# A change to a kernel

A Trainium2 kernel in raw Bass. Each change is traced through the code before it is run; then its result is given, and at the end why.

## The inputs

From the reference program:

~~~python
kernel_name = 'mk_seq_postln_d2_jaxref_r4_e9c903'
~~~

The reference program's inputs, by name, type and shape:

~~~text
L0_attn_x: float32 [8, 512, 256]
L0_attn_Wqkv: float32 [256, 768]
L0_attn_Wproj: float32 [256, 256]
L0_attn_bproj: float32 [256]
L0_attn_alpha: float32 [16]
L0_attn_beta: float32 [16]
L0_attn_gamma: float32 [16]
L0_attn_A: float32 [4, 32, 32]
L0_attn_Wphi1: float32 [4, 32, 16]
L0_attn_bphi1: float32 [4, 16]
L0_attn_Wphi2: float32 [4, 16, 4]
L0_attn_bphi2: float32 [4, 4]
L0_attn_Wpsi1: float32 [4, 32, 32]
L0_attn_bpsi1: float32 [4, 32]
L0_attn_ln_g: float32 [4, 32]
L0_attn_ln_b: float32 [4, 32]
L0_attn_Wpsi2: float32 [4, 32, 4]
L0_attn_bpsi2: float32 [4, 4]
L0_attn_mixing: float32 [4]
L0_attn_temp_scale: float32 []
L0_ffn_slot_query: float32 [1, 16, 256]
L0_ffn_d_Wq: float32 [256, 256]
L0_ffn_d_Wk: float32 [256, 256]
L0_ffn_d_Wv: float32 [256, 256]
L0_ffn_d_Wo: float32 [256, 256]
L0_ffn_d_bq: float32 [256]
L0_ffn_d_bk: float32 [256]
L0_ffn_d_bv: float32 [256]
L0_ffn_d_bo: float32 [256]
L0_ffn_c_Wq: float32 [256, 256]
L0_ffn_c_Wk: float32 [256, 256]
L0_ffn_c_Wv: float32 [256, 256]
L0_ffn_c_Wo: float32 [256, 256]
L0_ffn_c_bq: float32 [256]
L0_ffn_c_bk: float32 [256]
L0_ffn_c_bv: float32 [256]
L0_ffn_c_bo: float32 [256]
L0_ffn_e_ln_g: float32 [16, 256]
L0_ffn_e_ln_b: float32 [16, 256]
L0_ffn_e_W1: float32 [16, 256, 1024]
L0_ffn_e_b1: float32 [16, 1024]
L0_ffn_e_Wg: float32 [16, 256, 1024]
L0_ffn_e_bg: float32 [16, 1024]
L0_ffn_e_W2: float32 [16, 1024, 256]
L0_ffn_e_b2: float32 [16, 256]
L1_attn_Wq: float32 [256, 256]
L1_attn_Wk: float32 [256, 256]
L1_attn_Wv: float32 [256, 256]
L1_attn_Wo: float32 [256, 256]
L1_attn_gn_weight: float32 [256]
L1_attn_gn_bias: float32 [256]
L1_ffn_wqkv: float32 [2, 256, 1536]
L1_ffn_q_scale: float32 [2, 64]
L1_ffn_k_scale: float32 [2, 64]
L1_ffn_wo: float32 [2, 512, 256]
L1_ffn_ln_g: float32 [2, 256]
L1_ffn_ln_b: float32 [2, 256]
L1_ffn_w1: float32 [2, 256, 1364]
L1_ffn_b1: float32 [2, 1364]
L1_ffn_w2: float32 [2, 682, 256]
L1_ffn_b2: float32 [2, 256]
~~~

## The kernel

This version passes the check below. Parts that the changes do not touch are left out, as marked.

~~~python
import concourse.bass as bass
from concourse import mybir
from contextlib import ExitStack
F32 = mybir.dt.float32
BF16 = mybir.dt.bfloat16
ACT = mybir.ActivationFunctionType
ALU = mybir.AluOpType
AX = mybir.AxisListType
P = 128
SEQS, TOKENS, CH = 8, 512, 256
TILES = TOKENS // P
CHUNKS = CH // P
EPS = 1e-5
def split(ap, *sizes):
    names = "abcd"[:len(sizes)]
    return ap.rearrange(f"p ({' '.join(names)}) -> p {' '.join(names)}", **dict(zip(names, sizes)))
def spread(ap, shape):
    while len(ap.shape) < len(shape):
        ap = ap.unsqueeze(len(ap.shape))
    return ap.to_broadcast(list(shape))
def repeated(ap, count):
    return ap.unsqueeze(1).to_broadcast([ap.shape[0], count] + list(ap.shape[1:]))
# ... lines 23 to 25 left out
    def wait_ge(self, sem, value):
        if isinstance(sem, str):
            value += self.continues.get(sem, ("", 0))[1] if value else 0
            sem = self.s[sem]
        if value > self.seen.get(id(sem), 0):
            self.seen[id(sem)] = value
            self.e.wait_ge(sem, value)
class Chain:
    def __init__(self, sem):
        self.sem, self.n = sem, 0
    def up(self):
        self.n += 1
        return self.sem
class Ring:
    def __init__(self, banks, uses, counts):
        self.banks, self.place, self.uses, self.counts = banks, {u: n for n, u in enumerate(uses)}, uses, counts
    def bank(self, use):
        return self.banks[self.place[use] % len(self.banks)]
    def emptied(self, use):
        n = self.place[use] - len(self.banks)
        if n < 0:
            return None
        kind, unit, index = self.uses[n]
        name, per, first, step = self.counts[kind]
        return name, unit * per + index // step + first
class Columns:
    def __init__(self, arena, at, end):
        self.arena, self.at, self.end = arena, at, end
    def take(self, n):
        at = self.at
        self.at += -(-n // 16) * 16
        assert self.at <= self.end, (self.at, self.end)
        return self.arena[:, at:at + n]
UNITS, UNIT, HALF, HD1, H1 = 32, 4, 8, 16, 16
STACK, ROWS = 96, 8
LAG = 2
def tasks1():
    at = {(u, t): [] for u in range(-LAG, UNITS) for t in range(TILES)}
# ... lines 64 to 89 left out
    for n, step in enumerate(((3, 0), (3, 2), (3, 3))):
# ... lines 91 to 94 left out
MISC = ("qk", "v", "shift", "gate", "slot", "proj", "turn0", "turn1")
class Block1:
# ... lines 97 to 100 left out
    def layout1(self):
# ... lines 102 to 107 left out
        self.ex = [split(r.take(UNIT * TOKENS), UNIT, TOKENS) for _ in range(3)]
        values.append(r.take(TILES * H1 * 32))
        self.values = [split(v, TILES, H1, 32) for v in values]
        self.stack = [r.take(2 * UNIT * TOKENS // 2) for _ in range(4)]
# ... lines 112 to 124 left out
        r.at = here
        g = r.take(16 + 9 * P)
        self.wqk = split(r.take(1024), CHUNKS, H1, 2 * HD1)
# ... lines 128 to 134 stand in the diff
        self.stacks_dram = nc.dram_tensor("stacks", (2 * SEQS, 2, STACK, HALF * TOKENS), BF16).ap()
        self.shift_dram = nc.dram_tensor("shifts", (UNITS, ROWS * UNIT, TOKENS), BF16).ap()
        self.dens_dram = nc.dram_tensor("dens", (SEQS, 2, UNIT, 4 * TOKENS), F32).ap()
        self.at1 = tasks1()
        uses = [x for x in EARLY1 if x[0] in MISC]
        for u in range(-LAG, UNITS):
            for t in range(TILES):
# ... lines 142 to 155 stand in the diff
            self.tensor1_task(e, w, *task)
        before = None
        for u, t in self.steps1():
            for j in range(UNIT):
                n = u + LAG
                if n < UNITS:
                    k = (n * TILES + t) * UNIT + j
                    stack = split(self.stack[n % 4].bitcast(BF16), 2, UNIT, TOKENS)
                    w.wait_ge("a_fetch%d" % (n % 4), 32 * (n // 4 + 1))
                    if k >= 3:
                        w.wait_ge("a_m", k - 2)
                    e.matmul(self.psum[:, k % 3], stack[0:STACK, 0, j, t * P:(t + 1) * P], stack[0:STACK, 1, j, :],
                             start=True, stop=True).then_inc(s["a_max"], 1)
                if u >= 0:
# ... lines 170 to 178 stand in the diff
            before = (u, t) if u >= 0 else None
            if t == 1 and 0 <= u + 1 < UNITS:
# ... lines 181 to 184 left out
        for kind, unit, index in TAIL:
# ... lines 186 to 189 left out
    def tensor1_values(self, e, w, u, t):
        s, b, g, k = self.s, u // 4, u % 4, u * TILES + t
        ex, v, bank = self.ex[k % 3], self.values[b % 2], self.psum[:, 5 + u % 2]
        w.wait_ge("a_e", 4 * k + 4)
        w.wait_ge("a_vr", 4 * b + 4)
        if t == 0 and u >= 2:
            w.wait_ge("a_out", u - 1)
        for j in range(UNIT):
            i = e.matmul(bank[32 * j:32 * j + 32, :], v[:, t, 4 * g + j, :], ex[:, j], start=t == 0, stop=t == TILES - 1, skip_group_check=True)
        i.then_inc(s["a_av"], 1)
    def tensor1_task(self, e, w, kind, unit, index):
# ... lines 201 to 208 stand in the diff
            w.wait_ge(("s_blk", "s_met", "s_con")[emptied[1]], 1)
        elif emptied:
            w.wait_ge(*emptied)
# ... lines 212 to 259 left out
    def tensor1_gate(self, e, w, k, bank):
        s, S = self.s, self.S
# ... lines 262 to 284 left out
        elif k == 8:
            terms, place = split(psi2, 4, 4, SEQS), split(S("spread16"), 4, P)
# ... lines 287 to 289 left out
    def scalar1(self, e, w):
        s = self.s
        for task in EARLY1:
            self.scalar1_task(e, w, *task)
        for u, t in self.steps1():
            if u >= 0:
                ex = self.ex[(u * TILES + t) % 3]
                for j in range(UNIT):
                    k = (u * TILES + t) * UNIT + j
# ... lines 299 to 305 stand in the diff
                if n >= 2:
                    w.wait_ge("a_sho%d" % (n % 2), 16 * (n // 2))
                e.activation(self.rows16[n % 2][0:ROWS * UNIT], self.psum[0:ROWS * UNIT, 7], ACT.Copy).then_inc(s["a_rows"], 1)
            for task in self.at1[u, t]:
                self.scalar1_task(e, w, *task)
        for kind, unit, index in TAIL:
            if kind == "s":
                self.scalar2_slot(e, w, unit)
# ... lines 314 to 320 stand in the diff
            if n >= 6:
# ... lines 322 to 325 left out
            if index == 0:
                w.wait_ge("a_setup", 1)
                e.activation(whole, bank, ACT.Copy, scale=self.alpha[:, unit % 2:unit % 2 + 1]).then_inc(s["a_whole"], 1)
            else:
                e.activation(whole, bank, ACT.Copy).then_inc(s["a_whole"], 1)
        elif kind == "v":
# ... lines 332 to 335 left out
            e.activation(self.values[unit % 2][:, index, :, 0:HD1], split(bank[:, 0:CH], H1, HD1), ACT.Copy).then_inc(s["a_vr"], 1)
# ... lines 337 to 364 left out
        s, S = self.s, self.S
        own = self.own1 = Chain(s["a_dve"])
# ... lines 367 to 369 left out
        for task in EARLY1[:2]:
            self.vector1_task(e, w, *task)
        self.vector1_setup(e, w)
        for task in EARLY1[2:]:
            self.vector1_task(e, w, *task)
        before = None
# ... lines 376 to 382 left out
                    e.tensor_reduce(mx[:, t, j:j + 1], self.psum[:, k % 3], AX.X, ALU.max, negate=True).then_inc(s["a_m"], 1)
# ... lines 384 to 391 left out
        for kind, unit, index in TAIL:
# ... lines 393 to 397 left out
        s, S, own = self.s, self.S, self.own1
# ... lines 399 to 413 left out
    def vector1_aside(self, e, w, u):
# ... lines 415 to 418 left out
        e.tensor_copy(self.sums[b % 2][:, g * TOKENS:(g + 1) * TOKENS], self.psum[:, 5 + u % 2]).then_inc(s["a_out"], 1)
    def vector1_shift(self, e, w, n):
        s, own, g = self.s, self.own1, n % 4
        mx, rest = (split(self.maxima[n % 2][:, at:at + 16], TILES, UNIT) for at in (0, 16))
        out = self.shift16[g]
        w.wait_ge("a_m", 16 * (n + 1))
        e.tensor_tensor(mx, mx, repeated(self.S("a_beta")[:, 4 * g:4 * g + 4], TILES), ALU.subtract).then_inc(own.up(), 1)
# ... lines 426 to 430 left out
        e.tensor_tensor(rest, mx, out[:, :, 0], ALU.subtract).then_inc(own.up(), 1)
# ... lines 432 to 438 stand in the diff
            w.wait_ge("a_den_l", 16 * (unit + 1))
            e.reciprocal(self.few, self.few).then_inc(s["a_inv"], 1)
        elif kind == "scale":
# ... lines 442 to 489 left out
        s, S, own, gated = self.s, self.S, self.own1, self.s["a_gated"]
# ... lines 491 to 520 left out
    def gpsimd1(self, e, w):
        s = self.s
        own = self.ownp1 = Chain(s["a_pool"])
# ... lines 524 to 528 left out
        for n in range(4):
            stack = self.stack[n]
            w.wait_ge("a_made_p", 6 + 2 * n)
            e.memset(stack[STACK:P, 0:UNIT * TOKENS // 2], 0.0).then_inc(s["a_made_p"], 1)
            w.wait_ge("a_made_p", 7 + 2 * n)
            e.tensor_copy(split(stack.bitcast(BF16), 2, UNIT * TOKENS)[STACK:P, 1],
                          self.S("ones5")[STACK:P].to_broadcast([P - STACK, UNIT * TOKENS])).then_inc(s["a_made_p"], 1)
        w.wait_ge("a_made_p", 14)
        for task in EARLY1:
            self.gpsimd1_task(e, w, *task)
# ... lines 539 to 549 stand in the diff
            self.cut1(e, w, own, s["a_cutp"], unit, index)
        elif kind == "v" and index == 0:
            w.wait_ge("n%d" % unit, 16)
            w.wait_ge("l_small", 16)
            e.tensor_tensor(self.x_nat[:, unit], self.x_nat[:, unit], repeated(self.S("a_bproj"), TILES), ALU.add).then_inc(s["a_bias"], 1)
        elif kind == "gather":
            rows = self.sums[unit % 2][HD1:P:32]
            w.wait_ge("a_out", 4 * unit + 4)
            w.wait_ge("a_gated", 15)
            if unit:
                w.wait_ge("a_inv_s", 16 * unit)
                w.wait_ge("a_scale", 4 * unit)
            e.dma_start(self.dens_dram[unit, 0], rows).then_inc(s["a_den_s"], 16)
            w.wait_ge("a_den_s", 16 * (unit + 1))
            e.dma_start(self.few, self.dens_dram[unit, 0].rearrange("j t -> (j t)").rearrange("(p n) -> p n", p=P)).then_inc(s["a_den_l"], 16)
        elif kind == "inverse":
            w.wait_ge("a_inv", unit + 1)
            e.dma_start(self.dens_dram[unit, 1].rearrange("j t -> (j t)").rearrange("(p n) -> p n", p=P), self.few).then_inc(s["a_inv_s"], 16)
            w.wait_ge("a_inv_s", 16 * (unit + 1))
            for j in range(4):
                e.dma_start(self.dens[32 * j:32 * j + 32], self.dens_dram[unit, 1, j:j + 1].to_broadcast([32, 4 * TOKENS])).then_inc(s["a_inv_l"], 16)
        elif kind == "norm":
            w.wait_ge("a_stat", unit + 1)
            self.rsqrt(e, w, self.norm1[unit % 2], s["a_rstd"])
# ... lines 574 to 615 left out
        s, (half, g2) = self.s, divmod(u, 2)
# ... lines 617 to 638 left out
        for at, src in runs:
            e.dma_start(to[at:at + src.shape[1]].rearrange("n q t -> q n t"), src).then_inc(s["a_st%d" % index], 16)
H2, SLOTS2, EXPERTS, HIDDEN = 16, 16, 16, 1024
# ... lines 642 to 650 stand in the diff
            "k_mm", "k_kv", "c_kb", "c_vb", "c_vo", "c_cp", "c_sc", "c_sub", "c_exp", "c_rden", "c_mul", "c_turn", "c_aT", "c_av", "c_x"]
    SEMS += ["l_e%d" % n for n in range(RING2)]
    CONTINUES = {"c_stat": ("a_stat", 8), "c_rstd": ("a_rstd", 8), "c_norm": ("a_rows", 32), "c_put0": ("a_put0", 8), "c_put1": ("a_put1", 8),
                 "c_xT0": ("a_whole", 32), "c_xT1": ("a_xTa", 8)}
    def layout2(self):
        r = Columns(self.arena, self.R, self.R + 11296)
        self.work2 = [r.take(2 * TOKENS + 16) for _ in range(2)]
        self.aT2 = [split(r.take(TILES * 2 * P), TILES, 2, P) for _ in range(2)]
# ... lines 659 to 671 stand in the diff
        r = Columns(self.arena, gathered, wide)
        self.e_bias = [r.take(HIDDEN) for _ in range(2)]
        self.u2, self.g2 = r.take(HIDDEN), r.take(HIDDEN)
        r = Columns(self.arena, gathered, wide)
        self.vblk = [split(r.take(256), CHUNKS, P) for _ in range(SEQS)]
        self.hid2 = Columns(self.arena, wide, wide + HIDDEN).take(HIDDEN)
# ... lines 678 to 683 stand in the diff
        self.p2 = [split(r.take(1024), TILES, CHUNKS, P) for _ in range(2)]
        self.norm2 = [r.take(64) for _ in range(2)]
    def query(self, b):
        return self.xT[:, b - 1, :, 1:] if b else self.first_query
    def tensor2_slot(self, e, w, n):
        s, ps, a, b, c = self.s, self.psum, n, n - 1, n - 2
        if n == 0:
# ... lines 691 to 696 stand in the diff
                w.wait_ge("a_xTd", a + 1)
                if a:
# ... lines 699 to 702 left out
            if 0 <= b < SEQS:
# ... lines 704 to 706 left out
                else:
                    w.wait_ge("a_e", 512)
                for k in range(TILES):
                    i = e.transpose(ps[:, 2 + t, k * P:(k + 1) * P], split(self.work2[b % 2][:, 0:1024], 2, TOKENS)[:, t, k * P:(k + 1) * P], self.ident)
                i.then_inc(s["s_turn"], 1)
        if c >= 0:
# ... lines 713 to 720 left out
            i.then_inc(s["s_take"], 1)
    def tensor2_queries(self, e, w, units):
        for unit in units:
            b, f = QUERIES[unit]
            w.wait_ge("l_cw", 64)
            w.wait_ge("q_x", unit)
            for c in range(CHUNKS):
                i = e.matmul(self.psum[:, 7], self.W2["c_Wq"][:, c, f * P:(f + 1) * P], self.xT[:, b, c, 1:], start=c == 0, stop=c == 1)
            i.then_inc(self.s["q_mm"], 1)
    def tensor2(self, e, w):
# ... lines 731 to 763 stand in the diff
        w.wait_ge("l_eb", 32)
        for q in range(4):
# ... lines 766 to 811 left out
        for n in range(SEQS + 4):
# ... lines 813 to 837 left out
            if 0 <= c < SEQS:
                w.wait_ge("c_aT", 2 * c + 2)
                w.wait_ge("c_cp", c + 1)
                for pair in range(2):
                    if c:
                        w.wait_ge("c_x", 2 * (c - 1) + pair + 1)
# ... lines 844 to 847 left out
            if 0 <= d < SEQS:
                w.wait_ge("c_norm", d + 1)
                for k in range(CHUNKS):
                    bank = self.bank2(w, "turn%d" % k, d)
                    for t in range(TILES):
                        i = e.transpose(bank[:, t * P:(t + 1) * P], self.x_nat[:, d, t, k * P:(k + 1) * P], self.ident)
                    i.then_inc(s["c_put%d" % k], 1)
# ... lines 855 to 861 stand in the diff
        place = uses.index((kind, unit))
        if place >= 2:
            kind, unit = uses[place - 2]
            w.wait_ge(*{"vo": ("c_cp", unit + 1), "pT0": ("c_aT", 2 * unit + 1), "pT1": ("c_aT", 2 * unit + 2), "turn0": ("c_xT0", unit + 1), "turn1": ("c_xT1", unit + 1)}[kind])
        return self.psum[:, 4 + place % 2]
    @property
    def uses2(self):
        uses = []
# ... lines 870 to 872 left out
    def scalar2_slot(self, e, w, n):
        s, ps, a, b = self.s, self.psum, n, n - 1
        for t in range(2):
            if a < SEQS:
                work = split(self.work2[a % 2][:, 0:1024], 2, TOKENS)
                st = self.work2[a % 2][:, 1024:]
                w.wait_ge("s_neg", 2 * a + t + 1)
                e.activation(work[:, t], work[:, t], ACT.Exp, bias=st[:, t:t + 1], accum_out=st[:, 4 + t:5 + t]).then_inc(s["s_exp"], 1)
            if 0 <= b < SEQS:
                w.wait_ge("s_turn", 2 * b + t + 1)
                if b >= 2:
                    w.wait_ge("s_take", b - 1)
                e.activation(self.aT2[b % 2][:, :, t], split(ps[:, 2 + t], TILES, P), ACT.Copy).then_inc(s["s_aT"], 1)
    def scalar2_queries(self, e, w, units):
        for unit in units:
            b, f = QUERIES[unit]
            w.wait_ge("q_mm", unit + 1)
# ... lines 890 to 896 stand in the diff
                if q:
                    w.wait_ge("x_turn", 2 * q)
                for n in range(2):
                    w.wait_ge("x_up", 4 * q + 2 * which + n + 1)
                    e.activation(out[:, n * 512:(n + 1) * 512], ps[:, 2 * which + n], ACT.Silu).then_inc(s["x_act"], 1)
                self.scalar2_queries(e, w, self.queries_in(q, which))
            for n in range(2):
# ... lines 904 to 906 left out
                e.activation(hidT[:, 4 * n:4 * n + 4], split(ps[:, 4 + n], 4, P), ACT.Copy).then_inc(s["x_hidT"], 1)
# ... lines 908 to 942 left out
    def vector2_slot(self, e, w, n):
        s, ps, a, c = self.s, self.psum, n, n - 2
# ... lines 945 to 947 left out
        if a < SEQS:
            work = split(self.work2[a % 2][:, 0:1024], 2, TOKENS)
            st = self.work2[a % 2][:, 1024:]
            for t in range(2):
# ... lines 952 to 956 left out
                e.tensor_reduce(st[:, t:t + 1], work[:, t], AX.X, ALU.max, negate=True).then_inc(s["s_neg"], 1)
        if c >= 0:
            g_view = split(self.gathered, CHUNKS, H2, SEQS, SLOTS2)
            w.wait_ge("s_take", c + 1)
# ... lines 961 to 963 left out
        if a < SEQS:
            own = self.own1
            for t in range(2):
                w.wait_ge("s_exp", 2 * a + t + 1)
                e.reciprocal(st[:, 8 + t:9 + t], st[:, 4 + t:5 + t]).then_inc(own.up(), 1)
                w.wait_ge(own.sem, own.n)
                e.tensor_scalar(work[:, t], work[:, t], st[:, 8 + t:9 + t], None, ALU.mult).then_inc(s["s_norm"], 1)
# ... lines 971 to 1003 stand in the diff
            w.wait_ge("x_down", 2 * q + 1)
            e.tensor_copy(tmp, ps[:, 6, 0:256]).then_inc(s["x_back"], 1)
# ... lines 1006 to 1017 left out
        for n, (bias, scale) in enumerate((("c_bk", 0.25), ("c_bv", 1.0))):
# ... lines 1019 to 1027 left out
        for n in range(SEQS + 2):
# ... lines 1029 to 1035 left out
            if a < SEQS:
# ... lines 1037 to 1043 left out
                e.tensor_tensor(x.rearrange("p (g r s) -> p r g s", r=4, s=SLOTS2), scores, spread(split(mx, 4, 16), [P, 4, 16, SLOTS2]), ALU.subtract).then_inc(s["c_sub"], 1)
            if 0 <= c < SEQS:
                for pair in range(2):
                    y = self.x_nat[:, c, 2 * pair:2 * pair + 2]
                    w.wait_ge("c_av", 2 * c + pair + 1)
                    w.wait_ge("s_bias", c + 1)
                    e.tensor_tensor(y, y, split(ps[:, 6 + pair], 2, 256), ALU.add).then_inc(s["c_x"], 1)
                if c >= 2:
# ... lines 1052 to 1069 stand in the diff
            if n < SEQS:
                x = split(self.s2[n % 3][:, 0:1024], 64, SLOTS2)
                w.wait_ge("c_rden", n + 1)
                e.tensor_tensor(x, x, spread(self.s2[n % 3][:, 1152:1216], [P, 64, SLOTS2]), ALU.mult).then_inc(s["c_mul"], 1)
# ... lines 1074 to 1089 left out
    def sync2(self, e, w):
        s = self.s
# ... lines 1092 to 1105 stand in the diff
        for n, name in enumerate(("e_b1", "e_bg")):
            e.dma_start(self.e_bias[n][0:EXPERTS], self.dram[name]).then_inc(s["l_eb"], 16)
# ... lines 1108 to 1114 left out
    def expert2(self, e, o):
        m, x = ORDER2[o]
        e.dma_start(self.ring2[o % RING2], self.dram[m][x]).then_inc(self.s["l_e%d" % (o % RING2)], 16)
H3, HD3 = 8, 32
SLOTS3 = SEQS + 3
class Block3:
# ... lines 1121 to 1128 left out
    def layout3(self):
# ... lines 1130 to 1142 left out
        uses = []
# ... lines 1144 to 1187 left out
    def bank3(self, w, kind, unit, index):
        emptied = self.ring3.emptied((kind, unit, index))
# ... lines 1190 to 1195 left out
        bank = self.bank3(w, kind, b, g)
# ... lines 1197 to 1201 left out
        bank = self.bank3(w, "nat", b, pair)
# ... lines 1203 to 1209 left out
        bank = self.bank3(w, "kt", b, g)
# ... lines 1211 to 1217 left out
        bank = self.bank3(w, "st", b, g)
# ... lines 1219 to 1238 left out
        qk, vn, a, s3, bank = self.qk3[b % 2], self.vn3[b % 2], self.a3[g], self.state3[g], self.psum[:, 6 + g]
# ... lines 1240 to 1257 left out
        bank = self.bank3(w, "stat", b, g)
# ... lines 1259 to 1262 left out
        bank = self.bank3(w, "wo", b, pair)
# ... lines 1264 to 1320 left out
                e.tensor_tensor(x, x, split(self.psum[:, self.ring3.bank(("wo", c, pair))], 2, CH), ALU.add).then_inc(self.s["r_x"], 1)
# ... lines 1322 to 1339 left out
        e.tensor_tensor(self.state3[g], split(self.psum[:, self.ring3.bank(("st", b, g)), 0:3 * P], 3, P), repeated(self.S("same_head32"), 3), ALU.mult).then_inc(self.s["r_mask"], 1)
# ... lines 1341 to 1346 left out
    def vector3_sums(self, e, w, b, g):
        own, st = self.own1, self.st3[g]
# ... lines 1349 to 1354 left out
    def vector3_mean(self, e, w, b, g):
        own, st = self.own1, self.st3[g]
# ... lines 1357 to 1362 left out
    def vector3_normed(self, e, w, b, g):
        own, st, S = self.own1, self.st3[g], self.S
# ... lines 1365 to 1387 left out
        own, s3 = self.ownp1, self.state3[g]
# ... lines 1389 to 1392 left out
    def gpsimd3_rsqrt(self, e, w, b, g):
        own, st = self.ownp1, self.st3[g]
# ... lines 1395 to 1421 left out
    for since, kind, index in PARTS_MLP[(slot - MLP_FIRST) % MLP_STEP][part - 1]:
# ... lines 1423 to 1430 left out
class Block4:
    SEMS = ["m_shifted", "l_wqk4", "l_wv4", "l_wo4", "l_w1", "l_w2", "l_rot", "t_qa", "t_rn", "m_hTa", "m_gelu", "m_half", "m_hp", "m_gate", "m_lin", "m_w2", "t_o"]
    CONTINUES = {
        "t_qk": ("x_up", 16), "t_v": ("x_turn", 8), "t_turn": ("s_turn", 16), "t_sc": ("s_sc", 16), "t_pT": ("c_turn", 16), "t_av": ("c_av", 16), "t_wo": ("q_mm", 16),
        "m_back0": ("s_take", 8), "m_back1": ("c_sc", 8),
        "t_qp": ("c_exp", 8), "t_sq": ("s_exp", 16), "t_vn": ("a_vr", 48), "t_pTa": ("c_aT", 16), "t_oa": ("c_cp", 8), "t_exp": ("x_act", 16), "m_yTa": ("x_hidT", 8),
        "t_pna": ("s_aT", 16),
        "t_kT": ("x_mul", 4), "t_ss": ("x_back", 4), "t_rot": ("h_v", 5), "t_max": ("c_rden", 8), "t_neg": ("c_sub", 8), "t_pn": ("c_x", 16),
        "t_rden": ("a_xTd", 8), "t_pTd": ("s_add", 16), "t_x": ("a_x", 48), "t_norm": ("s_norm", 16), "m_stat": ("a_stat", 24), "m_norm": ("a_norm", 16),
        "m_hTd": ("s_neg", 16), "m_hid": ("k_kv", 2), "m_xw": ("s_gath", 8), "m_yTd": ("x_out", 5), "f_add": ("a_m", 544), "f_stat": ("a_prep", 32),
        "f_norm": ("a_out", 48), "m_rstd": ("a_rstd", 24), "m_bias": ("c_mul", 8), "f_rstd": ("s_bias", 8), "t_rotary": ("a_cutp", 44)}
    def layout4(self):
        top = Columns(self.arena, self.END - 10240, self.END)
        self.wqkv4, self.wo4 = split(top.take(3072), CHUNKS, 3, H4 * HD4), split(top.take(1024), PAIRS, CH)
        self.w1, self.w2 = split(top.take(3072), CHUNKS, 2, HID_TILES, P), split(top.take(1792), HID_TILES + 1, CH)
        small = Columns(self.arena, self.small_from, self.small_from + 3152)
# ... lines 1447 to 1458 left out
        self.hT = split(r.take(1024), CHUNKS, TOKENS)
        self.hidden = [r.take(512) for _ in range(HID_TILES - 1)] + [r.take(256)]
        self.kept_dram = self.nc.dram_tensor("kept_x", (SEQS, P, TILES * CH), F32).ap()
        uses = []
# ... lines 1463 to 1475 left out
    def emptied4(self, w, kind, m, index):
        place = self.ring4.place[kind, m, index] - 4
        if place < 0:
            return
        kind, m, index = self.ring4.uses[place]
# ... lines 1481 to 1542 left out
        bank = self.bank4("qk"[side], i, 0)
# ... lines 1544 to 1552 left out
    def tensor4_scores(self, e, w, i):
# ... lines 1554 to 1556 left out
        for group in range(2):
            for hh in range(2):
                self.emptied4(w, "s", i, 2 * group + hh)
            for pair in (2 * group, 2 * group + 1):
                for half in range(2):
                    at, end = (64 * half if t else P), 3 * 64 + 64 * half
# ... lines 1563 to 1570 left out
        bank = split(self.bank4("w", i, pair), 2, 2, P)
# ... lines 1572 to 1581 left out
    def tensor4_attend(self, e, w, i):
        first = i % TILES == 0
# ... lines 1584 to 1619 left out
    def tensor4_mlp(self, e, w, slot, part):
        s = self.s
        for m, kind, index in mlp_pieces(slot, part):
# ... lines 1623 to 1625 left out
            if kind == "down":
# ... lines 1627 to 1631 left out
                for k in range(HID_TILES):
                    last = k == HID_TILES - 1
# ... lines 1634 to 1690 left out
        at, pr, rden = 0 if i % TILES else P, split(self.probs[i % 2][:, 0:2048], H4, 2 * P), self.probs[i % 2][:, 2064:2072]
# ... lines 1692 to 1713 left out
        at = 0 if i % TILES else P
# ... lines 1715 to 1722 left out
        at = 0 if i % TILES else 1
# ... lines 1724 to 1728 left out
        s, S = self.s, self.S
        for m, kind, index in mlp_pieces(slot, part):
# ... lines 1731 to 1784 left out
        at = 0 if i % TILES else P
# ... lines 1786 to 1795 left out
        at, rn = 0 if i % TILES else P, self.work4[i % 2][:, 2064:2072]
# ... lines 1797 to 1811 left out
        e.scalar_tensor_tensor(mx[:, q4], mx[:, q4], -1.0, rn[:, q4], ALU.mult, ALU.mult).then_inc(self.s["t_neg"], 1)
# ... lines 1813 to 1837 left out
        for half in range(2):
# ... lines 1839 to 1849 left out
        at = 0 if i % TILES else 1
# ... lines 1851 to 1855 left out
        s, S, own = self.s, self.S, self.own1
# ... lines 1857 to 1865 left out
        for m, kind, index in mlp_pieces(slot, part):
# ... lines 1867 to 1901 left out
        s, own, b, some = self.s, self.own1, m % SEQS, slice(2 * pair, 2 * pair + 2)
        x, small = self.x_nat[:, b, some], self.norm4[1]
# ... lines 1904 to 1920 left out
        s, own = self.s, self.ownp1
# ... lines 1922 to 1943 left out
        for at, scales in ((0, rot[:, 1024:1152]), (512, rot[:, 1152:1280])):
# ... lines 1945 to 2031 left out
class Program(Block1, Block2, Block3, Block4):
    SEMS = ["l_keep", "l_small", "l_late", "l_wqkv", "l_wproj", "l_wqk", "edge"] + [n % b for n in ("x%d", "n%d") for b in range(SEQS)]
    COLUMNS = 206 * 256 + 448
    def __init__(self, nc, dram, small_at, out):
        self.nc, self.dram, self.small_at, self.out = nc, dram, small_at, out
    def build(self):
# ... lines 2038 to 2041 left out
        with ExitStack() as ctx:
            self.s = {n: ctx.enter_context(nc.semaphore(n)) for names in (Program.SEMS, *(block.SEMS for block in blocks)) for n in names}
            self.s.update({n: self.s[earlier] for n, (earlier, _) in continues.items()})
            self.arena = ctx.enter_context(nc.sbuf_tensor("arena", [P, self.COLUMNS], F32))
            self.psum = ctx.enter_context(nc.psum_tensor("banks", [P, 8, 512], F32))
# ... lines 2047 to 2054 left out
    def layout(self):
        r = Columns(self.arena, 0, self.COLUMNS)
# ... lines 2057 to 2063 stand in the diff
        self.ident = self.S("identity")
        self.R, self.END = r.at, self.COLUMNS
# ... lines 2066 to 2069 left out
    def S(self, name):
        group, at, n = self.small_at[name]
        return self.pieces[group][:, at:at + n]
# ... lines 2073 to 2109 left out
        stats, mv, own = split(small[:, 0:24], TILES, 6), split(small[:, 24:32], TILES, 2), self.own1
# ... lines 2111 to 2118 left out
        own, mv = self.ownp1, split(small[:, 24:32], TILES, 2)
# ... lines 2120 to 2130 left out
def _padded(w, shape):
    import numpy as np
    out = np.zeros(shape, w.dtype)
    out[tuple(slice(0, n) for n in w.shape)] = w
    return out
def _constants():
# ... lines 2137 to 2156 left out
    half = np.arange(0, 64, 2, dtype=f4)
# ... lines 2158 to 2170 left out
    big = f4(-3.0e38)
    out["window_mask"] = np.concatenate([np.where(i > j, big, f4(0)), np.where(i < j, big, f4(0))], 1).astype(f4)
    return out
def _layouts(inp):
    import numpy as np
    I = {k: np.asarray(v) for k, v in inp.items()}
    A = {k[8:]: v for k, v in I.items() if k.startswith("L0_attn_")}
    D = {k[7:]: v for k, v in I.items() if k.startswith("L0_ffn_")}
# ... lines 2179 to 2184 left out
    big, small = {}, {}
    big["x"] = A["x"]
    big["xT"] = A["x"].reshape(8, 512, 2, 128).transpose(3, 0, 2, 1).reshape(128, -1)
    W = A["Wqkv"]
# ... lines 2189 to 2209 left out
    small["a_lng"] = A["ln_g"].reshape(128, 1)
    small["a_lnb"] = A["ln_b"].reshape(128, 1)
    small["a_psi2"] = block_diag(A["Wpsi2"], 32, 4)
# ... lines 2213 to 2224 stand in the diff
    small["e_lng"] = np.tile(D["e_ln_g"], (8, 1))
    small["e_lnb"] = np.tile(D["e_ln_b"], (8, 1))
    big["e_b1"] = D["e_b1"].reshape(16, 1024)
# ... lines 2228 to 2230 left out
        big[n] = np.stack([_chunked(w) for w in D[n]])
# ... lines 2232 to 2257 left out
        (big if n in ("decay_q", "decay_k") else small)[n] = a
    at, groups = {}, {}
# ... lines 2260 to 2263 left out
        at[n] = (group, sum(q.shape[1] for q in parts), a.shape[1])
        parts.append(a)
    for group, parts in groups.items():
        big[group] = np.concatenate(parts, 1)
    return {n: np.ascontiguousarray(a, np.float32) for n, a in big.items()}, at
def kernel(**inputs):
# ... lines 2270 to 2273 left out
    dram = {n: nc.dram_tensor(f"in_{n}", a.shape, mybir.dt.float32, kind="ExternalInput").ap() for n, a in arrays.items()}
# ... lines 2275 to 2278 left out
~~~

## The check

Each version is built for the chip and then run in the instruction-level simulator with its race detector on. The run must end, and the outputs must be finite and agree with the reference within bounds. A version can fail by a data race, a semaphore race, a deadlock, NaN or inf, wrong values, a read of memory that it has not written, or a refusal by the build. The simulator fills memory that was never written with NaN and refuses most reads of bytes that still belong to an earlier tile.

## Change 1, to the kernel above

~~~diff
--- before.py
+++ after.py
@@ -128,7 +128,8 @@
         self.g_mean = split(g[:, 0:16], CHUNKS, SEQS)
         self.g_flat = g[:, 0:16]
         self.g_area = [g[:, 16 + i * P:16 + (i + 1) * P] for i in range(9)]
-        self.meet, self.const = split(r.take(512), CHUNKS, 256), r.take(16)[:, 0:2]
+        assert r.at <= self.END - 512
+        self.meet = split(self.arena[:, self.END - 512:self.END], CHUNKS, 256)
         once = self.sums[1]
         self.slot_w = [split(once[:, at:at + 512], CHUNKS, CH) for at in (0, 512)]
         self.q_blk, self.q_T = split(once[:, 1024:1536], CHUNKS, 16, 16), split(once[:, 1536:1568], CHUNKS, 16)
@@ -142,14 +143,21 @@
                 if t == 1 and 0 <= u + 1 < UNITS:
                     uses.append(("shift", u + 1, 0))
                 uses += [x for x in self.at1[u, t] if x[0] in MISC]
-        uses += [x for x in TAIL if x[0] in MISC]
+        tail = [x for x in TAIL if x[0] in MISC]
         self.misc = Ring([7], uses, {
             "qk": ("a_whole", 2, 1, 1), "v": ("a_vr", 4, 1, 1), "shift": ("a_rows", 1, 1, 1), "gate": ("a_gated", 0, 1, 1), "slot": ("slot", 0, 0, 1),
             "proj": ("a_x", 4, 1, 1), "turn0": ("a_xTd", 1, 1, 1), "turn1": ("a_xTa", 1, 1, 1)})
+        self.misc_tail = Ring([7, 6], tail, self.misc.counts)
+        self.misc_last = uses[-1]
     def steps1(self):
         for u in range(-LAG, UNITS):
             for t in range(TILES):
                 yield u, t
+    def bank1(self, use):
+        return self.psum[:, self.misc_tail.bank(use) if use in self.misc_tail.place else self.misc.bank(use)]
+    def exp_bank1(self, k):
+        late = (UNITS - LAG) * TILES * UNIT
+        return 3 + k % 2 if k < late else (3, 4, 0, 1, 2)[(k - late) % 5]
     def tensor1(self, e, w):
         s = self.s
         for task in EARLY1:
@@ -170,9 +178,14 @@
                     k = (u * TILES + t) * UNIT + j
                     stack = split(self.stack[u % 4].bitcast(BF16), 2, UNIT, TOKENS)
                     w.wait_ge("a_shl%d" % (u % 4), 16 * (u // 4 + 1))
-                    if k >= 2:
+                    late = k - (UNITS - LAG) * TILES * UNIT
+                    if late >= 5:
+                        w.wait_ge("a_e", k - 4)
+                    elif late >= 2:
+                        w.wait_ge("a_m", 4 * TILES * UNITS)
+                    elif k >= 2:
                         w.wait_ge("a_e", k - 1)
-                    e.matmul(self.psum[:, 3 + k % 2], stack[:, 1, j, t * P:(t + 1) * P], stack[:, 0, j, :],
+                    e.matmul(self.psum[:, self.exp_bank1(k)], stack[:, 1, j, t * P:(t + 1) * P], stack[:, 0, j, :],
                              start=True, stop=True).then_inc(s["a_exp"], 1)
                 if j == 1 and before is not None:
                     self.tensor1_values(e, w, *before)
@@ -201,8 +214,18 @@
         s = self.s
         if kind not in MISC:
             return
-        bank = self.psum[:, 7]
-        emptied = self.misc.emptied((kind, unit, index))
+        use = (kind, unit, index)
+        bank = self.bank1(use)
+        if use in self.misc_tail.place:
+            emptied = self.misc_tail.emptied(use)
+            if self.misc_tail.place[use] == 0:
+                last, unit_before, index_before = self.misc_last
+                name, per, first, step = self.misc.counts[last]
+                emptied = name, unit_before * per + index_before // step + first
+            elif self.misc_tail.place[use] == 1:
+                emptied = "a_out", UNITS
+        else:
+            emptied = self.misc.emptied(use)
         if emptied and emptied[0] == "a_gated":
             w.wait_ge("a_gated", GATE_OUT[emptied[1] - 1])
         elif emptied and emptied[0] == "slot":
@@ -299,7 +322,7 @@
                     w.wait_ge("a_exp", k + 1)
                     if u * TILES + t >= 3:
                         w.wait_ge("a_av", u * TILES + t - 2)
-                    e.activation(ex[:, j], self.psum[:, 3 + k % 2], ACT.Exp).then_inc(s["a_e"], 1)
+                    e.activation(ex[:, j], self.psum[:, self.exp_bank1(k)], ACT.Exp).then_inc(s["a_e"], 1)
             if t == 1 and 0 <= u + 1 < UNITS:
                 n = u + 1
                 w.wait_ge("a_shift", n + 1)
@@ -314,7 +337,7 @@
             else:
                 self.scalar1_task(e, w, kind, unit, index)
     def scalar1_task(self, e, w, kind, unit, index):
-        s, S, bank = self.s, self.S, self.psum[:, 7]
+        s, S, bank = self.s, self.S, self.bank1((kind, unit, index)) if kind in MISC else None
         if kind == "qk":
             n = 2 * unit + index
             w.wait_ge("a_qk", n + 1)
@@ -432,7 +455,7 @@
         w.wait_ge(own.sem, own.n)
         e.tensor_copy(out[:, :, 1], rest).then_inc(s["a_prep"], 1)
     def vector1_task(self, e, w, kind, unit, index):
-        s, own, bank = self.s, self.own1, self.psum[:, 7]
+        s, own, bank = self.s, self.own1, self.bank1((kind, unit, index)) if kind in MISC else None
         if kind == "qk" and unit < 2:
             self.cut1(e, w, own, s["a_cutv"], unit, index)
         elif kind == "inverse":
@@ -539,11 +562,8 @@
         for u, t in self.steps1():
             for task in self.at1[u, t]:
                 self.gpsimd1_task(e, w, *task)
-        for kind, unit, index in TAIL:
-            if kind == "s":
-                self.gpsimd2_slot(e, w, unit)
-            else:
-                self.gpsimd1_task(e, w, kind, unit, index)
+        for task in TAIL:
+            self.gpsimd1_task(e, w, *task)
     def gpsimd1_task(self, e, w, kind, unit, index):
         s, own = self.s, self.ownp1
         if kind == "qk" and unit >= 2:
@@ -642,9 +662,10 @@
 RING2, EARLY2 = 10, 6
 ORDER2 = [(m, 4 * q + j) for q in range(4) for m in ("e_W1", "e_Wg", "e_W2") for j in range(4)]
 QUERIES = [(b, f) for b in range(SEQS) for f in range(CHUNKS)]
-TAIL = [("apply", 6, 0), ("gather", 7, 0), ("turn0", 6, 0), ("turn1", 6, 0), ("s", 0, 0), ("s", 1, 0), ("inverse", 7, 0), ("s", 2, 0), ("scale", 7, 0), ("scale", 7, 1),
-        ("proj", 7, 0), ("proj", 7, 1), ("s", 3, 0), ("proj", 7, 2), ("proj", 7, 3), ("norm", 7, 0), ("s", 4, 0), ("apply", 7, 0), ("s", 5, 0), ("turn0", 7, 0), ("turn1", 7, 0),
+TAIL = [("gather", 7, 0), ("apply", 6, 0), ("s", 0, 0), ("turn0", 6, 0), ("turn1", 6, 0), ("s", 1, 0), ("inverse", 7, 0), ("s", 2, 0), ("s", 3, 0), ("scale", 7, 0), ("scale", 7, 1),
+        ("proj", 7, 0), ("proj", 7, 1), ("proj", 7, 2), ("proj", 7, 3), ("norm", 7, 0), ("s", 4, 0), ("apply", 7, 0), ("s", 5, 0), ("turn0", 7, 0), ("turn1", 7, 0),
         ("s", 6, 0), ("s", 7, 0), ("s", 8, 0), ("s", 9, 0)]
+FIRST_QUERIES = 4
 class Block2:
     SEMS = ["l_slot", "l_dw", "l_cw", "l_eb", "s_mm", "s_blk", "s_met", "s_con", "s_sc", "s_turn", "s_take", "s_add", "s_neg", "s_norm", "s_gath", "s_exp", "s_aT", "s_bias",
             "h_mm", "h_v", "h_p", "h_hT", "h_zero", "q_mm", "q_x", "x_up", "x_act", "x_turn", "x_hidT", "x_down", "x_back", "x_mul", "x_out",
@@ -659,13 +680,17 @@
         gathered = r.at
         self.gathered = r.take(CHUNKS * H2 * P)
         wide = r.at
-        self.W2 = {n: split(r.take(512), CHUNKS, CH) for n in ("d_Wv", "d_Wo", "c_Wq", "c_Wk", "c_Wv", "c_Wo")}
+        wv, self.wo_d = r.take(512), [split(r.take(512), 2, CH)]
+        self.wv_d = self.arena[:, wide:wide + 512 + HD1]
+        self.W2 = {n: split(r.take(512), CHUNKS, CH) for n in ("c_Wq", "c_Wk", "c_Wv", "c_Wo")}
+        self.W2["d_Wv"] = split(wv, CHUNKS, CH)
         self.ring2_at = r.at
         r = Columns(self.arena, self.R, gathered)
         self.padded = r.take(CHUNKS * EXPERTS * 32)
         self.first_query = split(r.take(1024), CHUNKS, TOKENS)
         slots = r.take(256 * 4 + 32)
         self.o2, self.h2, self.tmp2 = (slots[:, n * 256:(n + 1) * 256] for n in range(3))
+        self.headsT = split(slots[:, 256:768], 4, P)
         self.oT, self.st2 = split(slots[:, 768:1024], CHUNKS, P), slots[:, 1024:]
         self.kvT = split(r.take(512), 2, CHUNKS, P)
         self.chosen = split(r.take(512), EXPERTS, 32)
@@ -678,6 +703,8 @@
         r = Columns(self.arena, self.ring2_at, self.ring2_at + RING2 * 2048)
         self.ring2 = [r.take(2048) for _ in range(RING2)]
         r = Columns(self.arena, self.R + 22336, r.at)
+        assert r.end + 512 <= self.END - 512
+        self.wo_d.append(split(self.arena[:, r.end:r.end + 512], 2, CH))
         self.kblk = split(r.take(512), CHUNKS, SEQS, 32)
         self.vo = [split(r.take(512), CHUNKS, CH) for _ in range(3)]
         self.s2 = [r.take(1024 + 192) for _ in range(3)]
@@ -691,6 +718,7 @@
             w.wait_ge("a_m", 512)
             w.wait_ge("s_met", 1)
             w.wait_ge("s_con", 1)
+            w.wait_ge("a_e", 4 * TILES * UNITS)
         for t in range(2):
             if a < SEQS:
                 w.wait_ge("a_xTa", a + 1)
@@ -731,33 +759,29 @@
         s, ps, W = self.s, self.psum, self.W2
         g3 = split(self.gathered, CHUNKS, H2, P)
         w.wait_ge("s_gath", SEQS)
-        w.wait_ge("l_dw", 32)
+        w.wait_ge("l_dw", 48)
         w.wait_ge("a_out", 32)
-        for hd in range(H2):
+        for g in range(4):
             for c in range(CHUNKS):
-                i = e.matmul(ps[:, 6, hd * 16:hd * 16 + 16], g3[:, c, hd], W["d_Wv"][:, c, hd * 16:hd * 16 + 16], start=c == 0, stop=c == 1)
+                for j in range(4):
+                    at = c * CH + (4 * g + j) * 16
+                    i = e.matmul(ps[32 * j:32 * j + 32, 6, g * P:(g + 1) * P], self.wv_d[:, at:at + 32], g3[:, c, 4 * g + j], start=c == 0, stop=c == 1, skip_group_check=True)
         i.then_inc(s["h_mm"], 1)
         self.tensor2_queries(e, w, (0,))
         w.wait_ge("h_v", 1)
+        for g in range(4):
+            i = e.matmul(ps[:, 0, 0:256], self.headsT[:, g], self.wo_d[g // 2][:, g % 2], start=g == 0, stop=g == 3)
+        i.then_inc(s["h_mm"], 1)
+        self.tensor2_queries(e, w, (1, 2))
+        w.wait_ge("h_v", 3)
         for c in range(CHUNKS):
-            i = e.transpose(ps[:, 3, c * P:(c + 1) * P], self.tmp2[:, c * P:(c + 1) * P], self.ident)
+            i = e.transpose(ps[:, 2, c * P:(c + 1) * P], self.h2[:, c * P:(c + 1) * P], self.ident)
         i.then_inc(s["h_mm"], 1)
-        self.tensor2_queries(e, w, (1,))
         w.wait_ge("h_v", 2)
-        for c in range(CHUNKS):
-            i = e.matmul(ps[:, 0, 0:256], self.oT[:, c], W["d_Wo"][:, c], start=c == 0, stop=c == 1)
-        i.then_inc(s["h_mm"], 1)
-        self.tensor2_queries(e, w, (2,))
-        w.wait_ge("h_v", 3)
         for c in range(CHUNKS):
             i = e.transpose(ps[:, 1, c * P:(c + 1) * P], self.o2[:, c * P:(c + 1) * P], self.ident)
         i.then_inc(s["h_mm"], 1)
-        self.tensor2_queries(e, w, (3, 4))
-        w.wait_ge("h_v", 5)
-        for c in range(CHUNKS):
-            i = e.transpose(ps[:, 2, c * P:(c + 1) * P], self.h2[:, c * P:(c + 1) * P], self.ident)
-        i.then_inc(s["h_mm"], 1)
-        self.tensor2_queries(e, w, (5,))
+        self.tensor2_queries(e, w, (3,))
         hT = split(self.padded, CHUNKS, EXPERTS, 32)
         hidT = split(self.hid2, 8, P)
         w.wait_ge("h_hT", 1)
@@ -855,7 +879,7 @@
             if n == SEQS + 1:
                 self.tensor3_slot(e, w, 0)
     def queries_in(self, q, place):
-        unit = 6 + 4 * q + place
+        unit = FIRST_QUERIES + 4 * q + place
         return (unit,) if unit < len(QUERIES) else ()
     def bank2(self, w, kind, unit):
         uses = self.uses2
@@ -890,7 +914,7 @@
             e.activation(self.query(b)[:, f], self.psum[:, 7], ACT.Identity, bias=self.S("c_bq")[:, f:f + 1]).then_inc(self.s["q_x"], 1)
     def scalar2(self, e, w):
         s, ps = self.s, self.psum
-        self.scalar2_queries(e, w, range(6))
+        self.scalar2_queries(e, w, range(FIRST_QUERIES))
         hidT = split(self.hid2, 8, P)
         for q in range(4):
             for which, out in enumerate((self.u2, self.g2)):
@@ -971,33 +995,32 @@
     def vector2(self, e, w):
         s, S, ps, own = self.s, self.S, self.psum, self.own1
         o, h, tmp, st = self.o2, self.h2, self.tmp2, self.st2
+        w.wait_ge("s_turn", 2 * SEQS)
+        e.tensor_tensor(o, S("d_bo"), S("slot"), ALU.add).then_inc(own.up(), 1)
         w.wait_ge("h_mm", 1)
-        e.tensor_tensor(tmp, ps[:, 6, 0:256], S("d_bv"), ALU.add).then_inc(s["h_v"], 1)
+        e.tensor_tensor(self.headsT, split(ps[:, 6], 4, P), spread(S("d_bv"), [P, 4, P]), ALU.add).then_inc(s["h_v"], 1)
         e.tensor_copy(self.chosen[0:EXPERTS], spread(self.ident[0:EXPERTS, 0:EXPERTS], [EXPERTS, EXPERTS, 32])).then_inc(own.up(), 1)
         w.wait_ge("h_mm", 2)
-        e.tensor_copy(self.oT, split(ps[:, 3, 0:256], CHUNKS, P)).then_inc(s["h_v"], 1)
+        w.wait_ge(own.sem, own.n)
+        e.tensor_tensor(o, o, ps[:, 0, 0:256], ALU.add).then_inc(s["h_v"], 1)
+        w.wait_ge("h_v", 2)
+        e.bn_stats(st[:, 0:6], o).then_inc(own.up(), 1)
+        w.wait_ge(own.sem, own.n)
+        e.bn_aggr(st[:, 6:8], st[:, 0:6]).then_inc(s["h_p"], 1)
+        w.wait_ge("h_p", 1)
+        e.scalar_tensor_tensor(h, o, st[:, 6:7], S("e_lng"), ALU.subtract, ALU.mult).then_inc(own.up(), 1)
+        w.wait_ge("h_p", 3)
+        w.wait_ge(own.sem, own.n)
+        e.scalar_tensor_tensor(h, h, st[:, 8:9], S("e_lnb"), ALU.mult, ALU.add).then_inc(s["h_v"], 1)
+        hT = split(self.padded, CHUNKS, EXPERTS, 32)
         w.wait_ge("h_mm", 3)
-        e.tensor_tensor(o, ps[:, 0, 0:256], S("d_bo"), ALU.add).then_inc(own.up(), 1)
-        w.wait_ge(own.sem, own.n)
-        e.tensor_tensor(o, o, S("slot"), ALU.add).then_inc(s["h_v"], 1)
-        w.wait_ge("h_v", 3)
-        e.bn_stats(st[:, 0:6], o).then_inc(own.up(), 1)
-        w.wait_ge(own.sem, own.n)
-        e.bn_aggr(st[:, 6:8], st[:, 0:6]).then_inc(s["h_p"], 1)
-        w.wait_ge("h_mm", 4)
-        e.tensor_copy(self.oT, split(ps[:, 1, 0:256], CHUNKS, P)).then_inc(s["h_v"], 1)
-        w.wait_ge("h_p", 3)
-        e.tensor_scalar(h, o, st[:, 6:7], st[:, 8:9], ALU.subtract, ALU.mult).then_inc(own.up(), 1)
-        w.wait_ge(own.sem, own.n)
-        e.tensor_tensor(h, h, S("e_lng"), ALU.mult).then_inc(own.up(), 1)
-        w.wait_ge(own.sem, own.n)
-        e.tensor_tensor(h, h, S("e_lnb"), ALU.add).then_inc(s["h_v"], 1)
-        hT = split(self.padded, CHUNKS, EXPERTS, 32)
-        w.wait_ge("h_mm", 5)
         w.wait_ge("h_zero", 1)
         for c in range(CHUNKS):
             i = e.tensor_copy(hT[:, c, :, 0:SEQS].rearrange("p e b -> p b e"), split(ps[:, 2, c * P:(c + 1) * P], SEQS, EXPERTS))
         i.then_inc(s["h_hT"], 1)
+        w.wait_ge("h_mm", 4)
+        e.tensor_copy(self.oT, split(ps[:, 1, 0:256], CHUNKS, P)).then_inc(s["h_v"], 1)
+        w.wait_ge("h_v", 4)
         for q in range(4):
             w.wait_ge("x_act", 4 * q + 4)
             e.tensor_tensor(self.u2, self.u2, self.g2, ALU.mult).then_inc(s["x_mul"], 1)
@@ -1052,18 +1075,16 @@
                     w.wait_ge("c_norm", c - 1)
                 self.stats_of(e, w, "c_x", [2 * c + 1, 2 * c + 1, 2 * c + 2, 2 * c + 2], self.norm2[c % 2], self.x_nat[:, c], s["c_stat"])
         self.vector3_slot(e, w, 0)
-    def gpsimd2_slot(self, e, w, n):
-        c = n - 2
-        if c >= 0:
-            w.wait_ge("s_take", c + 1)
-            e.tensor_tensor(self.x_nat[:, c], self.x_nat[:, c], repeated(self.S("c_bo"), TILES), ALU.add).then_inc(self.s["s_bias"], 1)
     def gpsimd2(self, e, w):
         s, st, own = self.s, self.st2, self.ownp1
+        w.wait_ge("s_take", SEQS)
         e.memset(self.padded, 0.0).then_inc(s["h_zero"], 1)
         w.wait_ge("h_p", 1)
         e.tensor_scalar(st[:, 9:10], st[:, 7:8], EPS, None, ALU.add).then_inc(s["h_p"], 1)
         w.wait_ge("h_p", 2)
         e.tensor_tensor(st[:, 8:9], st[:, 9:10], self.half[:, 0:1], ALU.pow).then_inc(s["h_p"], 1)
+        for b in range(SEQS):
+            e.tensor_tensor(self.x_nat[:, b], self.x_nat[:, b], repeated(self.S("c_bo"), TILES), ALU.add).then_inc(s["s_bias"], 1)
         for b in range(SEQS):
             self.gpsimd2_values(e, w, b)
         for n in range(SEQS + 2):
@@ -1092,14 +1113,16 @@
         w.wait_ge("a_av", 4 * UNITS)
         w.wait_ge("a_st0", 48 * 16)
         w.wait_ge("a_st1", 48 * 16)
-        for n in ("d_Wv", "d_Wo"):
-            e.dma_start(self.W2[n], split(self.dram[n], CHUNKS, CH)).then_inc(s["l_dw"], 16)
+        wo = split(self.dram["d_Wo"], 4, CH)
+        e.dma_start(self.W2["d_Wv"], split(self.dram["d_Wv"], CHUNKS, CH)).then_inc(s["l_dw"], 16)
+        e.dma_start(self.wo_d[0], wo[:, 0:2]).then_inc(s["l_dw"], 16)
         for n in ("c_Wq", "c_Wk", "c_Wv", "c_Wo"):
             e.dma_start(self.W2[n], split(self.dram[n], CHUNKS, CH)).then_inc(s["l_cw"], 16)
         for o in range(EARLY2):
             self.expert2(e, o)
         w.wait_ge("a_xTd", SEQS)
         w.wait_ge("a_xTa", SEQS)
+        e.dma_start(self.wo_d[1], wo[:, 2:4]).then_inc(s["l_dw"], 16)
         for o in range(EARLY2, RING2):
             self.expert2(e, o)
         w.wait_ge("h_mm", 1)
@@ -2057,7 +2080,7 @@
         self.x_nat = split(r.take(SEQS * TILES * CH), SEQS, TILES, CH)
         self.xT = split(r.take(SEQS * CHUNKS * (TOKENS + 1)), SEQS, CHUNKS, TOKENS + 1)
         self.pieces = {"keep": r.take(self.dram["keep"].shape[-1])}
-        self.half, self.ident16 = r.take(64), r.take(64).bitcast(BF16)
+        self.half, self.const, self.ident16 = r.take(48), r.take(16)[:, 0:2], r.take(64).bitcast(BF16)
         self.small_from = r.at
         self.pieces["small"] = r.take(self.dram["small"].shape[-1])
         self.pieces["late"] = r.take(self.dram["late"].shape[-1])
@@ -2213,12 +2236,14 @@
     small["a_bpsi2"] = rows(A["bpsi2"].reshape(16, 1))
     small["a_mix"] = rows(np.repeat(A["mixing"], 4).reshape(16, 1))
     small["a_temp"] = rows(np.broadcast_to(A["temp_scale"], (16, 1)))
-    for n in ("d_Wq", "d_Wv", "d_Wo", "c_Wq", "c_Wk", "c_Wv", "c_Wo"):
+    for n in ("d_Wq", "d_Wv", "c_Wq", "c_Wk", "c_Wv", "c_Wo"):
         big[n] = _chunked(D[n])
     big["d_WkT"] = _chunked(D["d_Wk"].T)
+    big["d_Wo"] = _padded(D["d_Wo"].reshape(4, 4, 16, 256), (4, 4, 32, 256)).transpose(1, 2, 0, 3).reshape(128, -1)
+    small["d_bv"] = _padded(D["d_bv"].reshape(4, 4, 16), (4, 4, 32)).transpose(1, 2, 0).reshape(128, 4)
     for n in ("d_bq", "d_bk", "c_bq", "c_bk", "c_bv"):
         small[n] = col2(D[n])
-    for n in ("d_bv", "d_bo", "c_bo"):
+    for n in ("d_bo", "c_bo"):
         small[n] = bc(D[n])
     small["slot"] = np.tile(D["slot_query"][0], (8, 1))
     small["slotT"] = _chunked(D["slot_query"][0].T)
~~~

### Trace

**Step 1. The hunks in order.**
- `layout1`: `meet` moves to the top 512 columns; `const` leaves this region.
- Rings: `misc_tail` over banks 7 and 6; `exp_bank1` adds banks 0, 1, 2 from k = 480.
- `tensor1`: new waits on `a_e` and `a_m`.
- `tensor1_task`: tail banks and their release. `scalar1` and `vector1_task`: the same bank lookup.
- `gpsimd1`: the tail drops `gpsimd2_slot`; `TAIL` is reordered; `FIRST_QUERIES` = 4.
- `layout2`: `wo_d` (two pieces), `wv_d` of 528 columns, `headsT` over h2 and tmp2.
- `tensor2_slot`: a new `a_e` wait. `tensor2`: values come out transposed in bank 6, then projection, h2 turned, o2 turned.
- `queries_in` and `scalar2`: the new query count.
- `vector2`: rewritten, with new `h_v` increments.
- `gpsimd2`: the bias adds arrive after the `h_p` work.
- `sync2`: `l_dw` reaches 48.
- `layout`: `half` is 48 columns, `const` 16. `_layouts`: padded `d_Wo` and `d_bv`.

**Step 2. Late exp banks.** Does bank 0, 1 or 2 still hold maxima? `late` = k − 480.
- k = 480 and 481 use banks 3 and 4 and wait for `a_e` k − 1, so exp 478 and 479 are done.
- k = 482 to 484 use banks 0, 1, 2 after `a_m` = 4·4·32 = 512, which is every maximum. The maxima matmuls end at u = 29, so this wait can be met.
- k = 485 uses bank 3 and waits for `a_e` 481, which includes exp 480.
- k = 511 has late 31, bank 4; its predecessor 506 is covered by `a_e` 507.

The scalar side indexes the same function. Slot 0 then waits for `a_e` 512. These banks are ordered.

**Step 3. Tail ring.** Places are turn0/6 → 7, turn1/6 → 6, proj 0 to 3 → 7, 6, 7, 6, turn0/7 → 7, turn1/7 → 6. Place 0 waits for the last main-ring use. Place 1 waits for `a_out` 32, the copy of unit 31 out of bank 6. Place 2 waits for the evacuation of place 0, and so on. `tensor2` writes bank 6 after slot 7's `a_xTa` 8, and queries take bank 7 after `a_xTd` 8. The banks close.

**Step 4. The new value matmuls.** Do the starts destroy sums? For each g, c = 0 runs j = 0..3 with start, then c = 1 accumulates. Each j writes its own 32-partition quadrant. The Trainium skill's PSUM page gives the zero region as bank × quadrant, so only finished g groups lose their bits, not their data. Shapes: stationary [128, 32], moving [128, 128], output [32, 128], all legal. The upper 16 rows of each block are foreign values, met by the zero rows of padded `d_Wo`; finite values times zero vanish.

**Step 5. Extent of `wv_d`.** For c = 1, g = 3, j = 3, `at` = 256 + 240 = 496, so columns 496 to 527 are read. Columns 512 to 527 are the first 16 of `c_Wq`, directly after `wv`. Its load increments `l_cw`, but the tensor engine has waited only for `w.wait_ge("l_dw", 48)`; `l_cw` 64 is waited for in `tensor2_queries`, after these matmuls. The DMA page says that completion is not FIFO per issuing engine. By the printed lines this read may be unordered against the load. In time, the load is issued at `a_av` 128, a whole tail earlier, so it has very likely landed. A possible B.

**Step 6. Buffers in `vector2`.** o2 lies over aT2[0] and work2[1]. The vector has already waited for `s_take` 8 in slot 9, so both are dead. `headsT` is read up to `h_mm` 2, and h is written only after that wait. `padded` is cleared after `s_take` 8. `h_p` goes 1 (vector), 2, 3 (gpsimd), and h's second op waits for 3. These close.

**Step 7. Counts of `h_v`.** The old code increments on tmp (1), the first `oT` (2), o (3), the second `oT` (4) and h (5): five in all, matching the old `w.wait_ge("h_v", 5)`. The new code increments on `headsT` (1), o (2), h (3) and `oT` (4): four in all. Inside `tensor2` the waits 1, 3, 2 fit, since h2 is turned after 3, and o2 after 2. The vector's own `h_v` 4 also fits.

**Step 8. Does anything outside use the total?** The semaphore is handed on in Block4's `CONTINUES`: `"t_rot": ("h_v", 5)`. No hunk touches that line. `self.s.update({n: self.s[earlier] ...})` makes `t_rot` the same semaphore, and `wait_ge` does `value += self.continues.get(sem, ("", 0))[1]`. So a wait for `t_rot` v becomes a wait for 5 + v. The count now begins at 4, and after v rotations it stands at 4 + v. The old total was exactly five, so no unseen increment fills the gap.

First trip: the wait for rotation 1 asks for 6 while the semaphore holds 5, so it passes only if the producer runs a further rotation. Last trip: with N rotations, the wait asks for 5 + N and the semaphore stops at 4 + N. Nothing can meet it. The rotation code and its waiters are left out, but a consumer of the last rotation has to wait for it.

**Step 9. Other handed-on totals.** `x_act`, `x_back`, `x_mul` and `x_out` keep their places. `s_bias` still gets 8 increments, now in `gpsimd2`; vector reads them by `s_bias` c + 1. Gpsimd waits for `s_take` 8 and `h_p`, neither of which needs `s_bias`. `q_mm` and `q_x` still total 16: 4 first, then units 4 + 4q + place for places 0 to 3 would reach 19, and the guard cuts at 16; `queries_in` with q up to 3 covers units 4 to 15. `l_dw` has three increments and 48 is right. `h_mm` has 4 and is not handed on. Only `h_v` is off.

**Step 10. Space.** `wo_d[0]` takes the old `d_Wo` place, so `ring2_at` does not move. `half` and `const` together take 64, as before. The asserts depend on totals that cannot be formed from the printed lines.

**Step 11. Weighing.** Two faults are found. The 16-column read into `c_Wq` is met earlier, but its load has probably landed long before, and whether it is reported turns on how same-queue DMAs are treated. The `t_rot` offset is one too high on every schedule, and the last such wait can never be met. The forecast is a hang in Block4, with the race as the next candidate.

Verdict before the run: it deadlocks (chance of passing: 4 in 100).

### Result

The version failed with a data race.

~~~text
PsumBankConflict: PSUM bank conflict (core 0): PE WRITE(banks) and the earlier DVE READ(banks) both use PSUM bank 1, partitions 0-31, and nothing orders them: the earlier instruction is DVE instruction #992 and engine PE is only synchronized with DVE instructions through #991.
Prior Instruction I-19308 : DVE TensorCopy wait:S[h_mm]>=4 out=[dt.float32@arena_set+23200:[[53184, 128], [1, 256]]] in=[dt.float32@banks_set+512:[[4096, 128], [1, 256]]]  update:S[h_v]++1
Current Instruction I-3698 :  PE Matmult out=[dt.float32@banks_set+512:[[4096, 32], [1, 512]]] in=[dt.float32@arena_set+32192:[[53184, 128], [1, 512]], dt.float32@arena_set+20384:[[53184, 128], [1, 32]]] start_tensor_calc=True stop_tensor_calc=False tile_size=(128, 32) tile_position=(0, 0) 
~~~

## Trying a fix

The message pairs a PE matmul into bank 1, partitions 0-31, with the DVE copy that waits for `h_mm` 4 and raises `h_v`: `e.tensor_copy(self.oT, split(ps[:, 1, 0:256], CHUNKS, P))`. PE knows DVE only through #991; the copy is #992. The change put this copy after the one that raises `h_hT`, and dropped the tensor wait for `h_v` 5 that used to cover it. PE's highest `h_v` wait is now 3, so `h_hT` 1 releases the expert matmuls, whose gate outputs fill banks 0 to 3, while bank 1 is being read. PE has to wait for `h_v` 4 there; swapping the copies would delay `h_hT` instead. The same recount leaves four increments, so `t_rot` must continue from 4, as steps 7 and 8 found. Step 5's neighbour is wrong: `wo_d[0]` follows `wv`, and `l_dw` 48 covers it.

~~~diff
--- before.py
+++ after.py
@@ -786,4 +786,5 @@
         hidT = split(self.hid2, 8, P)
         w.wait_ge("h_hT", 1)
+        w.wait_ge("h_v", 4)
         w.wait_ge("l_eb", 32)
         for q in range(4):
@@ -1459,5 +1460,5 @@
         "t_qp": ("c_exp", 8), "t_sq": ("s_exp", 16), "t_vn": ("a_vr", 48), "t_pTa": ("c_aT", 16), "t_oa": ("c_cp", 8), "t_exp": ("x_act", 16), "m_yTa": ("x_hidT", 8),
         "t_pna": ("s_aT", 16),
-        "t_kT": ("x_mul", 4), "t_ss": ("x_back", 4), "t_rot": ("h_v", 5), "t_max": ("c_rden", 8), "t_neg": ("c_sub", 8), "t_pn": ("c_x", 16),
+        "t_kT": ("x_mul", 4), "t_ss": ("x_back", 4), "t_rot": ("h_v", 4), "t_max": ("c_rden", 8), "t_neg": ("c_sub", 8), "t_pn": ("c_x", 16),
         "t_rden": ("a_xTd", 8), "t_pTd": ("s_add", 16), "t_x": ("a_x", 48), "t_norm": ("s_norm", 16), "m_stat": ("a_stat", 24), "m_norm": ("a_norm", 16),
         "m_hTd": ("s_neg", 16), "m_hid": ("k_kv", 2), "m_xw": ("s_gath", 8), "m_yTd": ("x_out", 5), "f_add": ("a_m", 544), "f_stat": ("a_prep", 32),
~~~

The fourth `h_v` increment is the copy out of bank 1, so the wait orders every expert matmul after it. The copy needs only `h_mm` 4, which PE raises before this wait, so no cycle arises. With `t_rot` continuing from 4, the handed-on count matches the four increments. The remaining risk is a fault in left-out lines, such as the lifetime of `meet` or `wo_d[1]` at the new addresses; it looks moderate. Chance of passing: 85 in 100.

The patched version passed the check.

The run confirms that the two hunks together pass; neither was tested alone, and the patched version was not run on a chip. The `h_v` 4 wait cures the fault, giving up overlap of the bank 1 copy with the first expert matmuls. Copying `oT` before hT would also do. Try 1's "gate outputs" is loose: by `2 * which + n`, `u2` takes banks 0 and 1, `g2` 2 and 3. Its "needs only `h_mm` 4" omits the earlier `h_zero` wait.

## Why change 1 failed

The deciding rule is in the Trainium skill's PSUM page: a TensorE write and a VectorE read of one bank and quadrant must be ordered. Before the change, the second `oT` copy came ahead of h on the vector engine, so `w.wait_ge("h_v", 5)` covered it. On a chip an overlap raises PSUM_COLLISION and spoils the read; a complete overwrite before the copy would also give wrong `oT`.

The trace in hindsight. Step 7 went wrong. It listed the new order of the vector's increments and then said "Inside `tensor2` the waits 1, 3, 2 fit", which checks when bank 1 is filled but never when it is emptied. Step 3 followed banks only to the start of `tensor2`. The removed `h_v` 5 wait, the new `oT` copy after `h_hT`, and scalar's `ps[:, 2 * which + n]` already showed the uncovered read.

Step 8's arithmetic on the totals stands: four increments against `"t_rot": ("h_v", 5)`. The patched version sets 4. The hang itself was not seen, since the race stopped the check first, and the lines that wait for `t_rot` are left out.

Step 5 was also wrong, and so was Step 11 in counting it as a fault. The line `wv, self.wo_d = r.take(512), [split(r.take(512), 2, CH)]` places columns 512 to 527 of `wv_d` in the first 16 of `wo_d[0]`. Its load is one of the three that increment `l_dw`, and `w.wait_ge("l_dw", 48)` waits for all three in full. Step 10 already noted that `wo_d[0]` takes the old `d_Wo` place.

To carry over. When a rewrite moves a PSUM evacuation behind the increment that releases the next phase, find the next writer of that bank and the wait that covers the evacuation. Matching semaphore totals do not show this.
